# A change to a kernel

A Trainium2 kernel in raw Bass. Each change is traced through the code before it is run; then its result is given, and at the end why.

## The inputs

From the reference program:

~~~python
kernel_name = 'mk_gnn_preln_d1_gnn_r8_98e71b'
_drawn_inputs = setup_inputs
def setup_inputs(seed: int=0):
    np.random.seed(seed)
    _w = jnp.asarray
    def _rec_inputs():
        import jax
        import jax.numpy as jnp
        _gk = jax.random.key(seed)
        x = -0.0005121 + 1.001 * jax.random.normal(jax.random.fold_in(_gk, 1), (12500, 64), jnp.float32)
        _s = jax.random.randint(jax.random.fold_in(_gk, 2), (100000,), 0, 12500, jnp.int32)
        _d = jax.random.randint(jax.random.fold_in(_gk, 3), (100000,), 0, 12500, jnp.int32)
        _loop = jnp.arange(12500, dtype=jnp.int32)
        src = jnp.concatenate([_s, _d, _loop])
        dst = jnp.concatenate([_d, _s, _loop])
        _o = jnp.argsort(dst, stable=True)
        src = src[_o]
        dst = dst[_o]
        edge_weight1 = jax.random.uniform(jax.random.fold_in(_gk, 12), (212500, 1), jnp.float32, 0.0, 0.999999)
        return (x, src, dst, edge_weight1)
    x, src, dst, edge_weight1 = _rec_inputs()
    def _L0_gnn_setup():
        import jax, jax.numpy as jnp
        import numpy as np
        N_NODES = 6250
        N_EDGES = 100000
        NODE_NF = 64
        HIDDEN_NF = 128
        def _linear_params(key, fan_in, fan_out):
            kw, kb = jax.random.split(key)
            bound = 1.0 / np.sqrt(fan_in)
            W = jax.random.uniform(kw, (fan_in, fan_out), minval=-bound, maxval=bound, dtype=jnp.float32)
            b = jax.random.uniform(kb, (fan_out,), minval=-bound, maxval=bound, dtype=jnp.float32)
            return (W, b)
        key = jax.random.key(seed)
        ks = jax.random.split(key, 8)
        h = jax.random.normal(ks[0], (N_NODES, NODE_NF), dtype=jnp.float32)
        row = jax.random.randint(ks[1], (N_EDGES,), 0, N_NODES)
        col = jax.random.randint(ks[2], (N_EDGES,), 0, N_NODES)
        dist = jax.random.uniform(ks[3], (N_EDGES, 1), dtype=jnp.float32)
        eW1, eb1 = _linear_params(ks[4], 2 * NODE_NF + 1, HIDDEN_NF)
        eW2, eb2 = _linear_params(ks[5], HIDDEN_NF, HIDDEN_NF)
        nW1, nb1 = _linear_params(ks[6], HIDDEN_NF + NODE_NF, HIDDEN_NF)
        nW2, nb2 = _linear_params(ks[7], HIDDEN_NF, NODE_NF)
        return {'h': h, 'row': row, 'col': col, 'dist': dist, 'eW1': eW1, 'eb1': eb1, 'eW2': eW2, 'eb2': eb2, 'nW1': nW1, 'nb1': nb1, 'nW2': nW2, 'nb2': nb2}
    _L0_gnn_all = _L0_gnn_setup()
    _L0_gnn_in = {k: v for k, v in _L0_gnn_all.items() if k in ('eW1', 'eb1', 'eW2', 'eb2', 'nW1', 'nb1', 'nW2', 'nb2')}
    del _L0_gnn_all
    return {'x': x, 'src': src, 'dst': dst, 'edge_weight1': edge_weight1, 'L0_gnn_eW1': _L0_gnn_in['eW1'], 'L0_gnn_eb1': _L0_gnn_in['eb1'], 'L0_gnn_eW2': _L0_gnn_in['eW2'], 'L0_gnn_eb2': _L0_gnn_in['eb2'], 'L0_gnn_nW1': _L0_gnn_in['nW1'], 'L0_gnn_nb1': _L0_gnn_in['nb1'], 'L0_gnn_nW2': _L0_gnn_in['nW2'], 'L0_gnn_nb2': _L0_gnn_in['nb2']}
def setup_inputs(seed=0):
    import zlib
    import numpy as np
    out = dict(_drawn_inputs(seed))
    spreads = {}
    factors = {'edge_weight1': 43.543, 'L0_gnn_eb1': 2.706, 'L0_gnn_nb1': 4.602}
    for name, (base, spread) in spreads.items():
        noise = np.random.default_rng([zlib.crc32(name.encode()), seed]).standard_normal(out[name].shape)
        drawn = base * np.exp(spread * noise) if base else spread * noise
        out[name] = jnp.asarray(drawn.astype(out[name].dtype))
    for name, factor in factors.items():
        out[name] = (out[name] * factor).astype(out[name].dtype)
    return out
~~~

## The kernel

This version passes the check below. Parts that the changes do not touch are left out, as marked.

~~~python
import concourse.bass as bass
from concourse import mybir
from contextlib import ExitStack
N, NF, HF = 12500, 64, 128
E = 212500
P = 128
NB = (N + P - 1) // P
NPAD = NB * P
LAST = N - (NB - 1) * P
NBIN = NB + 1
C = 1664
LASTC = E - (P - 1) * C
GC = 4
SC = 32
NS = C // SC
LR = 2
R = 1 << LR
CHB = (SC * P + NBIN * (R - 1)) // (R * P) + 1
CH = CHB * P
CW = CHB * R
U = 4
NG = 469
# ... lines 23 to 28 stand in the diff
HC = SC // 2
def ge(eng, sem, val):
    if not isinstance(val, int) or val > 0:
        eng.wait_ge(sem, val)
def gnn(nc, x, src, dst, ew, eW1, eb1, eW2, eb2, nW1, nb1, nW2, nb2, out):
    fp32, bf16, i32, fp16 = mybir.dt.float32, mybir.dt.bfloat16, mybir.dt.int32, mybir.dt.float16
    ALU, ACT, AX = mybir.AluOpType, mybir.ActivationFunctionType, mybir.AxisListType
    ds = bass.ds
# ... lines 37 to 43 stand in the diff
        def sem(name):
            return ctx.enter_context(nc.semaphore(name))
        iof = sb("iof", [P, P], fp32)
        iob = sb("iob", [P, P], bf16)
        pidx = sb("pidx", [P, 1], fp32)
        identf = sb("identf", [P, P], fp32)
# ... lines 50 to 53 left out
        LD = sb("LD", [P, ND, P], bf16)
# ... lines 55 to 57 left out
        W1ab = sb("W1ab", [NF, 2, HF], fp32)
        c_bc = sb("c_bc", [P, HF], fp32)
        b2_bc = sb("b2_bc", [P, HF], fp32)
        msk = sb("msk", [P, 3], fp32)
        B2 = sb("B2", [P, U, HF], bf16)
        W2 = sb("W2", [HF, HF], fp32)
        eb1c = sb("eb1c", [HF, 1], fp32)
        nb1c = sb("nb1c", [HF, 1], fp32)
        nW1a = sb("nW1a", [NF, HF], fp32)
        nW1b = sb("nW1b", [HF, HF], fp32)
        nW2s = sb("nW2s", [HF, NF], fp32)
# ... lines 69 to 76 stand in the diff
            return BIG[:, a:a + n]
        VAL = part(0, 2 * C).rearrange("p (c w) -> p c w", w=2)
        SRC = part(2 * C, C).bitcast(i32)
        DST = part(3 * C, C).bitcast(i32)
        AO = [part(2 * C + k * GC * P, GC * P).rearrange("p (c a) -> p c a", a=P) for k in range(4)]
        o1 = 2 * C + 4 * GC * P
        BV = [part(o1 + k * 16 * CW, 16 * CW).rearrange("p (c v b) -> p c v b", v=2, b=CW) for k in range(2)]
        assert o1 + 32 * CW <= 4 * C
        o1 = 4 * C
        OHB = [part(o1 + k * 8 * CW, 8 * CW).rearrange("p (c b) -> p c b", b=CW) for k in range(2)]
        o1 += 16 * CW
        T32 = part(o1, C).bitcast(i32)
        AB = [part(o1 + k * GC * P, GC * P).rearrange("p (c a) -> p c a", a=P) for k in range(2)]
        o1 += 2 * GC * P
        OREC = o1
        REC = [part(o1 + k * CW * 4, CW * 4).bitcast(i32) for k in range(4)]
        o1 += 16 * CW
        HOT = SC * NBIN
        OHA = part(NPAD - HOT, HOT).bitcast(bf16)
        assert max(o1, 4 * C + 16 * CW + C) <= NPAD - HOT
        OHS = sb("OHS", [P, 2 * HOT], bf16)
        OH = [t.rearrange("p (u b r) -> p u b r", r=4, b=NBIN) for t in (OHA, OHS[:, :])]
        TWv = P3all[:, 0:2 * C].bitcast(fp32)
        BKN, LO = (P3all[:, a * C:(a + 1) * C] for a in (2, 3))
        NH = C // HC
        NQC = 4
        QC = C // NQC
        NF1 = NH // 8
        o1 = 4 * C
        HD = (NBIN + 15) // 16
        PLN = [P3all[:, o1 + j * (HD + 16) * QC:o1 + (j + 1) * (HD + 16) * QC] for j in range(2)]
        OA = [t[:, 0:HD * QC].rearrange("p (c h k) -> p c h k", h=HD, k=4) for t in PLN]
        OB = [t[:, HD * QC:].rearrange("p (l c) -> p l c", c=QC) for t in PLN]
# ... lines 110 to 116 left out
        CNT = scratch(HD, NH * 8).bitcast(fp16).rearrange("p (s l) -> p s l", l=16)
        SPREAD = scratch(HD, 8 * P).bitcast(fp16).rearrange("p (l b) -> p l b", b=P)
        PICK = scratch(4 * HD, 2 * HD).bitcast(fp16)[:, 0:4 * HD]
# ... lines 120 to 125 left out
        GA = sb("GA", [P, 4 * U * HF], fp32)
# ... lines 127 to 139 left out
        dd = ga([P, NS], fp32)
# ... lines 141 to 157 left out
        CB = 7
        NCH = NB // CB
# ... lines 160 to 164 left out
        b2s = XM[:, 0:3, :].rearrange("p a f -> p (a f)").bitcast(bf16).rearrange("p (q f) -> p q f", f=HF)
        b2r = SQ[:, 0:2, :].rearrange("p a f -> p (a f)")
        HT = [sb(f"HT{j}", [NF, CB * P], fp32) for j in range(2)]
        QS = [sb(f"QS{j}", [P, CB, HF], fp32) for j in range(2)]
        RS = [sb(f"RS{j}", [P, HF], fp32) for j in range(2)]
        RB = [sb(f"RB{k}", [P, U, 4], i32) for k in range(4)]
        G = [GA[:, k * HF:(k + 1) * HF] for k in range(4 * U)]
        OHb = [OHS[:, k * 512:(k + 1) * 512].rearrange("p (u a) -> p u a", a=P) for k in range(4)]
        OHT = [OHS[:, 2048 + k * 512:2048 + (k + 1) * 512] for k in range(2)]
# ... lines 174 to 177 left out
        F1 = E1 + E2
        IOJ = ED[:, 0:CH]
        IR = (NT + 15) // 16
        INI = ED[:, 3072:3072 + IR * 4].bitcast(i32)
        DCI = ED[:, CH:CH + NS * CHB].rearrange("p (s m) -> p s m", m=CHB)
        IOT = ED[:, 3584:3584 + NG]
        o1 = CH + NS * CHB
        MM = ED[:, o1:o1 + CH // 2].bitcast(bf16)
        MT = ED[:, o1 + CH // 2:o1 + CH // 2 + 256].bitcast(bf16)
# ... lines 187 to 193 stand in the diff
        s_x = [sem(f"s_x{j}") for j in range(2)]
# ... lines 195 to 203 stand in the diff
            return nc.values_load_multi_w_load_instructions(
                BT[0:1, ds(g * U, U)], engines=[engine], min_val=0, max_val=(NB - 1) * P,
                skip_runtime_bounds_check_because="BT is clipped to them when it is made")[1]
        block = ctx.enter_context(nc.Block())
        NU = 2 * SC // GC
        NR = NS // 2 * NU
# ... lines 210 to 215 left out
        when = {x: n for n, x in enumerate(x for x in map(step, range(NSLOT)) if x)}
# ... lines 217 to 219 left out
        def node_steps(parts):
            at = {}
            for q in range(NCH):
                t0 = 14 + 30 * q
                for name, off, f in parts:
                    if off is None:
                        for b in range(CB):
                            at.setdefault(t0 + 10 + 3 * b + name, []).append((f, q, b))
# ... lines 228 to 250 stand in the diff
            for t, a, sm in ((SRC, src, s["es"]), (DST, dst, s["ed"])):
                for r0, r1 in ((0, 112), (112, P - 1)):
                    e.dma_start(t[r0:r1, :], a[r0 * C:r1 * C].rearrange("(p c) -> p c", c=C)).then_inc(sm, 16)
                e.dma_start(t[P - 1:P, 0:LASTC], a[full:E].rearrange("(p c) -> p c", c=LASTC)).then_inc(sm, 16)
            e.wait_ge(s["ini"], 2)
            init_d = rec_d[0:16 * IR * P // R, :].rearrange("c (r w) -> (c r) w", w=4)
            for k in range(16):
                e.dma_start(init_d.rearrange("(a p r) w -> a p (r w)", a=16, p=P)[k], INI).then_inc(s["zero"], 16)
            for t, a in ((W1ab[:, 0, :], eW1[0:NF, :]), (W1ab[:, 1, :], eW1[NF:2 * NF, :]),
                         (c_bc[:, :], eW1[2 * NF:2 * NF + 1, :].broadcast_to([P, HF])),
                         (b2_bc[:, :], eb2.rearrange("(a n) -> a n", a=1).broadcast_to([P, HF])),
                         (W2[:, :], eW2), (eb1c[:, :], eb1.rearrange("(n a) -> n a", a=1)),
                         (nb1c[:, :], nb1.rearrange("(n a) -> n a", a=1)),
                         (nW1a[:, :], nW1[0:NF, :]), (nW1b[:, :], nW1[NF:NF + HF, :]), (nW2s[:, :], nW2),
                         (nb2_bc[:, :], nb2.rearrange("(a n) -> a n", a=1).broadcast_to([P, NF]))):
                e.dma_start(t, a).then_inc(s["w"], 16)
            def load_x(t, c0, nb, sm):
                rows = x[c0 * P:min(N, (c0 + nb) * P), :]
                k = rows.shape[0] // P
                e.dma_start(t[:, 0:k, :], rows[0:k * P, :].rearrange("(b p) f -> p b f", p=P)).then_inc(sm, 16)
                if k < nb:
                    e.dma_start(t[0:LAST, k, :], rows[k * P:, :]).then_inc(sm, 16)
            for q in range(NCH):
                ge(e, s["xm"], q - 1)
                if q == NCH - 1:
                    e.wait_ge(s["ms"], 4)
                load_x(XC[q % 2], q * CB, CB, s_x[q % 2])
                if q:
                    stage_out(e, q - 1)
            stage_out(e, NCH - 1)
# ... lines 281 to 283 left out
            def load_rec(i, k):
                g = i * 4 + k
                ge(e, s["st"], g - 3)
                ge(e, s["oh"], g - 3)
                e.dma_start(RB[k][:, :, :], rg[:, ds(g, 1), :, :].rearrange("p a u w -> p (a u) w"))\
                 .then_inc(s_rec[k], 16)
            for k in range(4):
                load_rec(0, k)
            with e.Fori(1, NG // 4) as i:
                for k in range(4):
                    load_rec(i, k)
# ... lines 295 to 309 stand in the diff
            e.memset(DST[:, LASTC:C], 0).then_inc(s["ms"], 1)
            e.memset(TWv[:, LASTC:C], 0.0).then_inc(s["ms"], 1)
            e.iota(iof[:, :], pattern=[[1, P]], base=0, channel_multiplier=0,
                   allow_small_or_imprecise_dtypes=True).then_inc(s["io"], 1)
            e.iota(pidx[:, :], pattern=[[0, 1]], base=0, channel_multiplier=1,
                   allow_small_or_imprecise_dtypes=True).then_inc(s["io"], 1)
            e.memset(ones[:, :], 1.0).then_inc(s["io"], 1)
            e.memset(onesf[:, :], 1.0).then_inc(s["io"], 1)
            e.memset(onef[:, :], 1.0).then_inc(s["io"], 1)
            iv = INI.rearrange("p (r w) -> p r w", w=4)
            e.memset(INI, 0).then_inc(s["cst"], 1)
            e.wait_ge(s["cst"], 1)
            e.memset(iv.bitcast(fp32)[:, :, 0:1], -1.0).then_inc(s["ini"], 1)
            e.iota(iv[:, :, 1:2], pattern=[[1, IR], [0, 1]], base=0, channel_multiplier=97).then_inc(s["ini"], 1)
            for t, pat, b0, cm in ((SI[:, :], [[CH, NS]], TRASH, 0), (DCI, [[CH // 2, NS], [P, CHB]], TRASH // 2, 1),
                                   (IOT, [[1, NG]], 0, 0), (IOJ, [[1, CH]], 0, 0), (IO4[:, :, :], [[1, NBIN], [0, 4]], 0, 0)):
                e.iota(t, pattern=pat, base=b0, channel_multiplier=cm,
                       allow_small_or_imprecise_dtypes=True).then_inc(s["io"], 1)
            e.wait_ge(s["zero"], 16 * 16)
            def rowhot(v):
                e.wait_ge(s["ps"], v // NU + 1)
                ge(e, s["so"], v - 3)
                o = v % NU * GC
                e.tensor_scalar(AO[v % 4][:, 0, :], iof[:, :], AF[v // NU % 2][:, o:o + 1], None, ALU.is_equal)\
                 .then_inc(s["a0"], 1)
            def scatter(q, c):
                if c == 0:
                    e.wait_ge(s["rec"], q + 1)
                else:
                    e.wait_ge(s["a1"], min(NR, 8 * q + 10 + c))
                e.indirect_dma_start(rec_d, bass.IndirectOffsetOnAxis(ap=IDX[q % 4][:, c:c + 1], axis=0),
                                     REC[q % 4][:, c * R * 4:(c + 1) * R * 4], None).then_inc(s[f"scat{q % 4}"], 16)
            for v in range(8 * (NS + 1) + 11):
                if v < NR and v % 2 == 0:
                    rowhot(v)
                for q, c in ((v // 8 - 1, v % 8 - 3), (v // 8 - 2, v % 8 + 5)):
# ... lines 346 to 352 stand in the diff
                    if u == 0:
                        ge(e, s["z1"], g - 3)
                        e.wait_ge(s_rec[k], i * 16 + 16)
                        e.sem_inc(s["gt"], 1)
                    e.indirect_dma_start(G[k * U + u], None, q_d,
                                         bass.IndirectOffsetOnAxis(ap=RB[k][:, u, 1:2], axis=0))\
# ... lines 359 to 361 left out
            with e.Fori(1, NG // 4) as i:
                for k in range(4):
                    gather(i, k)
            for k in range(NG % 4):
                gather(NG // 4, k)
        @block.vector
        def _(e):
            own = [0]
            def link(ins):
                own[0] += 1
                ins.then_inc(s_v, 1)
                e.wait_ge(s_v, own[0])
            def mark(ins):
                own[0] += 1
                ins.then_inc(s_v, 1)
                return own[0]
            e.wait_ge(s["io"], 5)
# ... lines 379 to 381 left out
            e.tensor_tensor(PICK, identf[0:4 * HD, 0:4 * HD], PICK, ALU.subtract).then_inc(s["pk"], 1)
# ... lines 383 to 387 left out
            for k in range(ND):
                ins = e.scalar_tensor_tensor(out=LD[:, k, :], in0=identf[:, :], scalar=float(1 << (POSB + k)),
                                             in1=Ls[:, :], op0=ALU.mult, op1=ALU.add)
            ins.then_inc(s["cm"], 1)
            e.wait_ge(s["es"], 48)
            for q in range(NQC):
                cs = slice(q * QC, (q + 1) * QC)
# ... lines 395 to 402 left out
                for b in range(16):
                    ins = e.tensor_scalar(OB[q % 2][:, b, :], LO[:, cs], float(b), None, ALU.is_equal)
                ins.then_inc(s["o1"], 1)
# ... lines 406 to 410 left out
            e.sem_inc(s["sp"], 1)
# ... lines 412 to 422 left out
            e.wait_ge(s["io"], 10)
            def onehot(b):
# ... lines 425 to 427 left out
                e.tensor_tensor(OH[i % 2][:, u:u + 2, :, :], iota_b, bk, ALU.is_equal).then_inc(s["o2"], 1)
            for b in range(LEAD):
                onehot(b)
            e.wait_ge(s["hc"], 1)
# ... lines 432 to 436 left out
            e.sem_inc(s["cc"], 1)
            e.wait_ge(s["lb"], 1)
# ... lines 439 to 443 left out
            e.sem_inc(s["dq"], 1)
            FIN = (NS - 1).bit_length() % 2
            def values():
                e.wait_ge(s["ed"], 48)
# ... lines 448 to 450 left out
            def block_tiles():
# ... lines 452 to 463 left out
                e.sem_inc(s["tl"], 1)
            def addresses():
                link(e.tensor_tensor(dl[:, :], gA[FIN][:, :], lbT[:, :], ALU.subtract))
                e.wait_ge(s["tb"], 1)
# ... lines 468 to 471 left out
                e.wait_ge(s["io"], 9)
                link(e.scalar_tensor_tensor(out=dl[:, :], in0=SI[:, :], scalar=cl[:, 2:3], in1=dl[:, :],
                                            op0=ALU.mult, op1=ALU.add))
                e.sem_inc(s["df"], 1)
            def differences():
                e.wait_ge(s["df"], 2)
# ... lines 478 to 482 left out
            def ranks(i, u):
                e.wait_ge(s["p2"], when[i, u] + 1)
                e.tensor_reduce(POS[i % 2].rearrange("p (r u) -> p r u", u=NU)[:, :, u],
                                banks[i % 2][:, 0:4 * NBIN].rearrange("p (b r) -> p r b", r=4),
                                axis=AX.X, op=ALU.max).then_inc(s["tt"], 1)
            def places(i):
                k = i % 2
                e.wait_ge(s["tt"], when[i, NU - 1] + 1)
# ... lines 491 to 497 left out
                e.tensor_tensor(BF[k][:, :], i2[:, :], i3[:, :], ALU.add).then_inc(s["ps"], 1)
# ... lines 499 to 512 left out
            def records(q):
# ... lines 514 to 516 left out
                rec = REC[k].rearrange("p (b w) -> p b w", w=4)
# ... lines 518 to 520 left out
                e.wait_ge(s["dd"], q + 1)
                m0 = mark(e.tensor_reduce(dsum[:, :], banks[4][:, 0:3 * CHB].rearrange("p (m k) -> p m k", k=3),
                                          axis=AX.X, op=ALU.add))
                e.tensor_copy(rec[:, :, 2:3].bitcast(fp32), z[:, CW:2 * CW].rearrange("p (b w) -> p b w", w=1))\
                 .then_inc(s["up"], 1)
# ... lines 526 to 530 left out
                e.scalar_tensor_tensor(out=IDX[k][:, :], in0=dsum[:, :], scalar=0.5, in1=DCI[:, q, :],
                                       op0=ALU.mult, op1=ALU.add).then_inc(s["dr"], 1)
                e.wait_ge(s_v, m2)
                e.tensor_scalar(rec[:, :, 0:1].bitcast(fp32), shi[:, :].rearrange("p (b w) -> p b w", w=1), -1.0,
                                None, ALU.add).then_inc(s["rec"], 1)
            def tile_blocks(k, half):
                if half == 0:
                    if k:
                        link(e.tensor_scalar(cl[:, 6:7], cl[:, 6:7], -float(NG), None, ALU.add))
                    e.tensor_scalar(MT[0:NB, 0:NG], IOT[0:NB, :],
                                    cl[0:NB, 6:7], None, ALU.is_ge).then_inc(s["m"], 1)
                else:
                    e.wait_ge(s["mb"], k + 1)
                    link(e.tensor_scalar(BT[0:1, k * NG:(k + 1) * NG], banks[0][0:1, 0:NG],
                                         float(NB - 1), float(HF), ALU.min, ALU.mult))
                    e.sem_inc(s["bt"], 1)
            def bc(t):
                return t.rearrange("p (b f) -> p b f", f=1).broadcast_to([P, CB, NF])
            def norm1(q, _):
# ... lines 550 to 556 left out
                if q == NCH - 3:
                    e.memset(X[:, CB - 1, :], 0.0).then_inc(s["ms"], 1)
                link(e.tensor_tensor(SQ[:, :, :], XM[:, :, :], XM[:, :, :], ALU.mult))
                link(e.tensor_reduce(st[:, 2, :], SQ[:, :, :], axis=AX.X, op=ALU.add))
                e.tensor_scalar(st[:, 2, :], st[:, 2, :], 1.0 / NF, EPS, ALU.mult, ALU.add).then_inc(s["var"], 1)
# ... lines 562 to 573 left out
            def rest2(q, b):
# ... lines 575 to 577 left out
                e.tensor_tensor(P3[2][:, o:o + HF], RS[B % 2][:, :],
                                P3[1][:, o:o + HF], ALU.subtract).then_inc(s["p3"], 1)
# ... lines 580 to 623 left out
            e.memset(AGG[:, OREC:NPAD], 0.0).then_inc(s["ad"], 1)
            def build(g, k, n):
# ... lines 626 to 628 left out
                for u in range(U):
                    ins = e.tensor_scalar(OHb[k][:, u, :], iob[:, :], RB[k][:, u, 0:1].bitcast(fp32),
                                          None, ALU.is_equal)
                ins.then_inc(s["oh"], 1)
            def weigh(i, k):
                for u in range(U):
                    e.wait_ge(s_g[k * U + u], i * 16 + 16)
                    ins = e.scalar_tensor_tensor(out=G[k * U + u], in0=c_bc[:, :],
                                                 scalar=RB[k][:, u, 2:3].bitcast(fp32),
                                                 in1=G[k * U + u], op0=ALU.mult, op1=ALU.add)
                ins.then_inc(s["st"], 1)
            def add(g, k):
                e.wait_ge(s["ap"], g + 1)
                vs = blocks(g, mybir.EngineType.DVE)
                for u, v in enumerate(vs):
                    e.wait_ge(s["ad"], g * U + (u + 1))
                    e.tensor_tensor(AGG[:, ds(v, P)], banks[6 + k % 2][:, u * P:(u + 1) * P],
                                    AGG[:, ds(v, P)], ALU.add).then_inc(s["ad"], 1)
            build(0, 0, 0)
            for k in range(4):
                build(k + 1, (k + 1) % 4, (k + 1) // 4)
                weigh(0, k)
                if k >= 2:
                    add(k - 2, k - 2)
            with e.Fori(1, NG // 4 - 1) as i:
                for k in range(4):
                    build(i * 4 + (k + 1), (k + 1) % 4, i + (k + 1) // 4)
                    weigh(i, k)
                    add(i * 4 + (k - 2), k % 4)
            for g in range(4 * (NG // 4 - 1), NG):
                if g + 1 < NG:
                    build(g + 1, (g + 1) % 4, (g + 1) // 4)
                weigh(g // 4, g % 4)
# ... lines 662 to 687 stand in the diff
            def warm():
                e.matmul(banks[7][:, :], ones[:, :],
                         ones[:, :].rearrange("p (a b) -> p a b", a=1).broadcast_to([P, 4, P]), start=True, stop=True)
            for k in range(20):
                warm()
            ring = (0, 1, 3, 5, 6, 7)
            def tally(h):
                q, f = h // (NH // NQC), h // 8
                if h % (NH // NQC) == 0:
                    e.wait_ge(s["o1"], q + 1)
                if h % 8 == 0:
                    ge(e, s["sm"], f - 5)
                for m in range(4):
                    c = HC * h - q * QC + m * 4
                    last = e.matmul(banks[ring[f % 6]][0:4 * HD, h % 8 * 64:h % 8 * 64 + 64],
# ... lines 703 to 705 left out
                if h % 8 == 7:
                    last.then_inc(s["f1"], 1)
                elif h % (NH // NQC) == NH // NQC - 1:
                    last.then_inc(s["oq"], 1)
            def pick(f):
                e.wait_ge(s["sm"], f + 1)
                ge(e, s["cs"], f - 1)
                v = SUMS[f % 2].rearrange("p (a j) -> p a j", j=4)
                for j in range(4):
                    last = e.matmul(banks[4 - f % 2 * 2][0:HD, 0:P], PICK.rearrange("p (h j) -> p j h", j=4)[:, j, :], v[:, :, j],
                                    start=(j == 0), stop=(j == 3))
                last.then_inc(s["rr"], 1)
            e.wait_ge(s["pk"], 1)
# ... lines 719 to 723 left out
            e.wait_ge(s["cs"], NF1)
            e.wait_ge(s["sp"], 1)
            for l in range(16):
                last = e.matmul(banks[2][:, 0:NH], SPREAD[:, l, :], CNT[:, :, l], start=(l == 0), stop=(l == 15))
            last.then_inc(s["hc"], 1)
            e.wait_ge(s["cc"], 1)
            e.matmul(banks[3][:, 0:NS], Lf[:, :], ccT[:, :], start=True, stop=True).then_inc(s["lb"], 1)
            e.wait_ge(s["cm"], 1)
            def ladder(i, u):
                z = banks[i % 2][:, 0:4 * NBIN]
                oh = OH[i % 2].rearrange("p u b r -> p u (b r)")
                e.wait_ge(s["o2"], 8 * i + u // 2 + 1)
                if u or i >= 2:
                    e.wait_ge(s["tt"], when[(i, u - 1) if u else (i - 2, NU - 1)] + 1)
                if u == 0:
                    e.wait_ge(s["lbb"], 4 * i + 4)
                    e.matmul(z, onesf[:, :], DG[:, :],
                             start=True, stop=False, skip_group_check=True).then_inc(s["bi"], 1)
# ... lines 742 to 745 left out
                e.matmul(z, LD[:, min(u, ND - 1), :], oh[:, u, :], start=False, stop=(u == NU - 1), skip_group_check=True)\
                 .then_inc(s["p2"], 1)
            def place(v):
# ... lines 749 to 751 left out
                e.wait_ge(s["bv"], v // 2 + 1)
                e.wait_ge(s["a0"], v // 2 + 1)
                e.wait_ge(s["a1"], v + 1)
                for k in range(GC):
                    last = e.matmul(banks[2 + q % 2][:, 0:2 * CW], AO[v % 4][:, k, :],
                                    BV[v // 2 % 2][:, v % 2 * GC + k, :, :].rearrange("p v b -> p (v b)"),
                                    start=(v % 8 == 0 and k == 0), stop=(v % 8 == 7 and k == GC - 1))
                last.then_inc(s["so"], 1)
            def chunks(q):
                e.wait_ge(s["mm"], 2 * q + 2)
                ge(e, s["dr"], q)
                for m in range(CHB):
                    last = e.matmul(banks[4][:, 3 * m:3 * m + 3], MM[0:NBIN, m * P:(m + 1) * P], dd3[0:NBIN, q, :],
                                    start=True, stop=True)
                last.then_inc(s["dd"], 1)
            def flip(q, hb):
# ... lines 768 to 774 left out
                for b in range(4 * hb, min(CB, 4 * hb + 4)):
                    last = e.matmul(banks[5][0:NF, (b - 4 * hb) * P:(b - 4 * hb + 1) * P],
                                    H[q % 2][:, b, :], identf[:, :], start=True, stop=True)
                last.then_inc(s["t1"] if hb else s["hd"], 1)
# ... lines 779 to 786 left out
            for t in range(NR + OFF + 3):
# ... lines 788 to 790 left out
                if t == 1:
                    e.wait_ge(s["tl"], 1)
                    e.matmul(banks[4][:, 0:1], Lf[:, :], cl[:, 4:5], start=True, stop=True).then_inc(s["tb"], 1)
                if t < OFF and step(t):
                    warm()
                if t == 3:
                    e.wait_ge(s["df"], 1)
                    e.matmul(banks[3][:, 0:NS], DM[:, :], dl[:, :], start=True, stop=True).then_inc(s["df"], 1)
# ... lines 799 to 802 left out
                if NSLOT < t <= NSLOT + 12 and (t - NSLOT - 1) % 3 == 0:
                    k = (t - NSLOT - 1) // 3
                    e.wait_ge(s["m"], k + 1)
                    e.matmul(banks[0][0:1, 0:NG], ones[0:NB, 0:1],
                             MT[0:NB, 0:NG],
                             start=True, stop=True).then_inc(s["mb"], 1)
                for f, q, b in node.get(t, ()):
                    f(q, b)
            def mA(g, k):
                e.wait_ge(s["oh"], g + 1)
                ge(e, s["oT"], g - 1)
                tp = TPb[k % 2]
                for u in range(U):
                    last = e.transpose(tp[:, u * P:(u + 1) * P], OHb[k][:, u, :], identb[:, :])
                last.then_inc(s["tp"], 1)
            def mB(g, k):
                vs = blocks(g, mybir.EngineType.PE)
                e.wait_ge(s["oT"], g + 1)
                e.wait_ge(s["st"], g + 1)
                ge(e, s["e1"], g - 1)
                for u, v in enumerate(vs):
                    z = banks[2 + k % 2][:, u * P:(u + 1) * P]
                    e.matmul(z, G[k * U + u], identf[:, :], is_transpose=True, start=True, stop=False)
                    for q in range(3):
                        last = e.matmul(z, P3[q][:, ds(v, HF)], OHT[k % 2][:, u * P:(u + 1) * P],
                                        start=False, stop=(q == 2))
                last.then_inc(s["z1"], 1)
            def mC(g, k):
                e.wait_ge(s["e1"], g + 1)
                ge(e, s["e2"], g - 1)
                z = banks[4 + k % 2]
                e.matmul(z[:, :], ones[:, :], B2[:, :, :].rearrange("p a b -> p (a b)"), start=True, stop=False)
                for u in range(U):
                    last = e.matmul(z[:, u * HF:(u + 1) * HF], E1[k % 2][:, u * P:(u + 1) * P], W2[:, :],
                                    start=False, stop=(u == U - 1))
                last.then_inc(s["z2"], 1)
            def mD(g, k):
                e.wait_ge(s["e2"], g + 1)
                e.wait_ge(s["of"], g + 1)
                ge(e, s["ad"], (g - 1) * U + 1)
                for u in range(U):
                    last = e.matmul(banks[6 + k % 2][:, u * P:(u + 1) * P], E2[k % 2][:, u * HF:(u + 1) * HF],
                                    OHf[k][:, u, :], start=True, stop=True)
                last.then_inc(s["ap"], 1)
# ... lines 847 to 866 stand in the diff
                mC(g - 1, (g - 1) % 4)
                mB(g, g % 4)
            mD(NG - 2, (NG - 2) % 4)
# ... lines 870 to 901 stand in the diff
            e.wait_ge(s["es"], 48)
            ewf = ew.rearrange("n a -> (n a)")
            for r0, r1 in ((0, 112), (112, P - 1)):
                e.dma_start(TWv[r0:r1, :], ewf[r0 * C:r1 * C].rearrange("(p c) -> p c", c=C)).then_inc(s["edc"], 16)
            e.dma_start(TWv[P - 1:P, 0:LASTC], ewf[full:E].rearrange("(p c) -> p c", c=LASTC)).then_inc(s["edc"], 16)
            def sums(f):
                e.wait_ge(s["f1"], f + 1)
                ge(e, s["rr"], f - 1)
                e.activation(SUMS[f % 2], banks[(0, 1, 3, 5, 6, 7)[f % 6]][0:4 * HD, :], ACT.Copy).then_inc(s["sm"], 1)
            def cnt(f):
                e.wait_ge(s["rr"], f + 1)
                e.activation(CNT[:, 8 * f:8 * f + 8, :].rearrange("p s l -> p (s l)"), banks[4 - f % 2 * 2][0:HD, 0:P],
                             ACT.Copy).then_inc(s["cs"], 1)
            def base(i):
                e.wait_ge(s["dq"], 1)
                ge(e, s["bi"], i)
                for r in range(4):
                    e.activation(DG[:, :].rearrange("p (b r) -> p b r", r=4)[:, :, r], identf[:, 0:NBIN], ACT.Copy,
                                 scale=lbR[:, 4 * i + r:4 * i + r + 1]).then_inc(s["lbb"], 1)
            def away(v):
                e.wait_ge(s["ps"], v // NU + 1)
                ge(e, s["a1"], v - 1)
                o = v % NU * GC
                for k in range(v % 2 == 0, GC):
                    ins = e.activation(AB[v % 2][:, k, :], iof[:, :], ACT.Abs,
                                       bias=AFn[v // NU % 2][:, o + k:o + k + 1])
                ins.then_inc(s["ab"], 1)
            def rowhot(v):
                e.wait_ge(s["ab"], v + 1)
                ge(e, s["so"], v - 3)
                k = int(v % 2 == 0)
                e.activation(AO[v % 4][:, k:GC, :], AB[v % 2][:, k:GC, :], ACT.Relu, scale=-1.0, bias=onesf[:, 0:1])\
                 .then_inc(s["a1"], 1)
            def chunksign(q, h):
# ... lines 936 to 938 left out
                e.activation(MM[0:NBIN, c], IOJ[0:NBIN, c], ACT.Sign, bias=lbn[0:NBIN, q:q + 1]).then_inc(s["mm"], 1)
# ... lines 940 to 942 left out
            def tohT(q, hb):
                if hb == 0 and q >= 2:
                    e.wait_ge(s_hq[q % 2], 32 * (q // 2))
# ... lines 946 to 949 left out
                e.activation(HT[q % 2][:, hb * 512:hb * 512 + n], banks[5][0:NF, 0:n], ACT.Copy).then_inc(s["ht"], 1)
            def split1(q, b):
# ... lines 952 to 956 left out
                e.activation(QS[q % 2][:, b, :], z[:, HF:2 * HF], ACT.Copy).then_inc(s["qc"], 1)
            def split2(q, b):
# ... lines 959 to 961 left out
                e.activation(P3[1][:, o:o + HF], RS[B % 2][:, :], ACT.Copy).then_inc(s["p2c"], 1)
# ... lines 963 to 970 left out
            e.wait_ge(s["edc"], 48)
            e.activation(VAL[:, :, 1:2], TWv.rearrange("p (c w) -> p c w", w=1), ACT.Copy).then_inc(s["vw"], 1)
# ... lines 973 to 984 left out
            def tcopy(g, k):
                e.wait_ge(s["tp"], g + 1)
                ge(e, s["z1"], g - 1)
                e.activation(OHT[k % 2], TPb[k % 2], ACT.Copy).then_inc(s["oT"], 1)
                ge(e, s["ap"], g - 3)
                e.activation(OHf[k], OHb[k], ACT.Copy).then_inc(s["of"], 1)
            def silu1(g, k):
                e.wait_ge(s["z1"], g + 1)
                ge(e, s["z2"], g - 1)
                e.activation(E1[k % 2], banks[2 + k % 2][:, :], ACT.Silu, bias=eb1c[:, :]).then_inc(s["e1"], 1)
            def silu2(g, k):
# ... lines 996 to 1022 stand in the diff
def kernel(**inputs):
    import numpy as _np
    import concourse.bacc as _bacc
    from concourse import mybir as _mybir
    from concourse.bass_utils import run_bass_kernel_spmd as _run
    nc = _bacc.Bacc("TRN2", target_bir_lowering=False, num_devices=1)
    arrays, args = {}, []
    for name in _INS:
        a = _np.ascontiguousarray(inputs[name])
        arrays[f"in_{name}"] = a
        args.append(nc.dram_tensor(f"in_{name}", a.shape, _mybir.dt.from_np(a.dtype), kind="ExternalInput").ap())
    out = nc.dram_tensor("out_0", (N, NF), _mybir.dt.float32, kind="ExternalOutput").ap()
    gnn(nc, *args, out)
    return _run(nc, [arrays], core_ids=[0]).results[0]["out_0"]
~~~

## The check

Each version is built for the chip and then run in the instruction-level simulator with its race detector on. The run must end, and the outputs must be finite and agree with the reference within bounds. A version can fail by a data race, a semaphore race, a deadlock, NaN or inf, wrong values, a read of memory that it has not written, or a refusal by the build. The simulator fills memory that was never written with NaN and refuses most reads of bytes that still belong to an earlier tile.

## Change 1, to the kernel above

~~~diff
--- before.py
+++ after.py
@@ -23,6 +23,9 @@
 NT = NG * U
 TRASH = NT * P // R
 CPT = P // R
+NFC = N // 512
+LASTF = (N - NFC * 512) // 4
+assert NFC * 512 + 4 * LASTF == N
 EPS = 1e-5
 POSB = 13
 ND = 24 - POSB
@@ -37,7 +40,8 @@
     rec_d = nc.dram_tensor("rec_d", (TRASH + NS * CH, R * 4), i32).ap()
     rows_d = rec_d[0:TRASH, :].rearrange("c (r w) -> (c r) w", w=4)
     q_d = nc.dram_tensor("q_d", (NPAD, HF), fp32).ap()
-    hT_d = nc.dram_tensor("hT_d", (NF, NPAD), fp32).ap()
+    hT_d = nc.dram_tensor("hT_d", (NF, NPAD + P), fp32).ap()
+    u_d = nc.dram_tensor("u_d", (HF, NPAD), fp32).ap()
     with ExitStack() as ctx:
         def sb(name, shape, dt):
             return ctx.enter_context(nc.sbuf_tensor(name, shape, dt))
@@ -69,8 +73,8 @@
         nb2_bc = sb("nb2_bc", [P, NF], fp32)
         P3all = sb("P3", [P, 3 * NPAD], bf16)
         P3 = [P3all[:, q * NPAD:(q + 1) * NPAD] for q in range(3)]
-        XA = P3all[:, 0:2 * NB * NF].bitcast(fp32).rearrange("p (b f) -> p b f", f=NF)
-        HA = P3all[0:NF, 2 * NB * NF:2 * NB * NF + 2 * NPAD].bitcast(fp32)
+        XA = P3all[:, 0:2 * NFC * 4 * NF].bitcast(fp32).rearrange("p (c f) -> p c f", f=4 * NF)
+        UA = P3all[:, 2 * NFC * 4 * NF:2 * NFC * 4 * NF + 2 * NPAD].bitcast(fp32)
         BIG = sb("BIG", [P, NPAD], fp32)
         AGG = BIG
         def part(a, n):
@@ -187,7 +191,10 @@
         assert o1 + CH // 2 + 256 <= 3072
         banks = [ctx.enter_context(nc.psum_tensor(f"bk{i}", [P, 512], fp32)) for i in range(8)]
         TPb = [banks[k][:, :].bitcast(bf16)[:, 0:512] for k in range(2)]
-        names = ("es sp bt pk oq sm cs rr hc fb cst io w ms ed edc o1 f1 cc lb tl tb df dq m mb o2 p2 tt lbb bi cm vw ps bv a0 ab a1 so mm dd dr up rec "
+        HU = HT[0][:, 0:P]
+        US = QS[0][:, 0, :]
+        XL = GA[:, 0:4 * NF]
+        names = ("hl um uc us fa es sp bt pk oq sm cs rr hc fb cst io w ms ed edc o1 f1 cc lb tl tb df dq m mb o2 p2 tt lbb bi cm vw ps bv a0 ab a1 so mm dd dr up rec "
                  "xm sq h t1 ht pq p1 r1 p2c p3 qc fin htd qd ini scat0 scat1 scat2 scat3 "
                  "gt oh st ad tp z1 z2 ap oT of e1 e2 zero var rt hd fz fu fo fd outs one").split()
         s = {n: sem("s_" + n) for n in names}
@@ -195,9 +202,11 @@
         s_hq = [sem(f"s_hq{j}") for j in range(2)]
         s_rec = [sem(f"s_rec{k}") for k in range(4)]
         s_g = [sem(f"s_g{k}") for k in range(4 * U)]
-        QB = 12
-        NQ = (NB + QB - 1) // QB
+        QC3 = 3
+        NQ = NFC // QC3 + 1
+        assert NFC % QC3 == 0
         s_fx = [sem(f"s_fx{k}") for k in range(NQ)]
+        s_fy = [sem(f"s_fy{k}") for k in range(NQ)]
         s_v = sem("s_v")
         NW = 12
         def blocks(g, engine):
@@ -228,23 +237,23 @@
                     else:
                         at.setdefault(t0 + off, []).append((f, q, None))
             return at
-        nchunk = [min(4, NB - 4 * q) for q in range((NB + 3) // 4)]
         full = (P - 1) * C
         def stage_out(e, q):
             e.wait_ge(s["ht"], 2 * (q + 1))
             e.dma_start(hT_d[:, q * CB * P:(q + 1) * CB * P], HT[q % 2][:, :]).then_inc(s_hq[q % 2], 16)
+            if q == NCH - 1:
+                e.dma_start(hT_d[:, NPAD:NPAD + P], HT[q % 2][:, 0:P]).then_inc(s_hq[q % 2], 16)
             e.wait_ge(s["qc"], CB * (q + 1))
             e.dma_start(q_d[q * CB * P:(q + 1) * CB * P, :].rearrange("(b p) f -> p b f", p=P),
                         QS[q % 2][:, :, :]).then_inc(s_hq[q % 2], 16)
         def store(e, q):
-            a, b = q * QB, min(NB, (q + 1) * QB)
-            e.wait_ge(s["fo"], min(len(nchunk), (b + 3) // 4))
-            rows = out[a * P:min(N, b * P), :]
-            k = rows.shape[0] // P
-            e.dma_start(rows[0:k * P, :].rearrange("(b p) f -> p b f", p=P), XA[:, a:a + k, :])\
-             .then_inc(s["outs"], 16)
-            if k < b - a:
-                e.dma_start(rows[k * P:, :], XA[0:LAST, a + k, :]).then_inc(s["outs"], 16)
+            e.wait_ge(s["fo"], min(NFC + 1, QC3 * (q + 1)))
+            if q < NQ - 1:
+                e.dma_start(out[q * QC3 * 512:(q + 1) * QC3 * 512, :].rearrange("(c p j) f -> p c (j f)", p=P, j=4),
+                            XA[:, q * QC3:(q + 1) * QC3, :]).then_inc(s["outs"], 16)
+            else:
+                e.dma_start(out[NFC * 512:N, :].rearrange("(p j) f -> p (j f)", j=4), XL[0:LASTF, :])\
+                 .then_inc(s["outs"], 16)
         @block.sync
         def _(e):
             e.wait_ge(s["ms"], 3)
@@ -295,15 +304,26 @@
             for k in range(NG % 4):
                 load_rec(NG // 4, k)
             e.wait_ge(s["z1"], NG)
-            for j in range(2):
-                e.wait_ge(s_hq[j], 32 * (NCH // 2))
+            e.wait_ge(s["us"], 16 * NB)
+            def load_u(q):
+                a, b = q * QC3 * 512, min(NPAD, (q + 1) * QC3 * 512)
+                e.dma_start(UA[:, a:b], u_d[:, a:b]).then_inc(s_fx[q], 16)
+            def load_nodes(q):
+                if q < NQ - 1:
+                    e.dma_start(XA[:, q * QC3:(q + 1) * QC3, :],
+                                x[q * QC3 * 512:(q + 1) * QC3 * 512, :].rearrange("(c p j) f -> p c (j f)", p=P, j=4))\
+                     .then_inc(s_fy[q], 16)
+                else:
+                    e.dma_start(XL[0:LASTF, :], x[NFC * 512:N, :].rearrange("(p j) f -> p (j f)", j=4))\
+                     .then_inc(s_fy[q], 16)
+            load_u(0)
             for q in range(NQ):
-                a, b = q * QB, min(NB, (q + 1) * QB)
-                e.dma_start(HA[:, a * P:b * P], hT_d[:, a * P:b * P]).then_inc(s_fx[q], 16)
-                load_x(XA[:, a:b, :], a, b - a, s_fx[q])
+                if q + 1 < NQ:
+                    load_u(q + 1)
+                load_nodes(q)
             for q in range(NQ):
                 store(e, q)
-            e.wait_ge(s["outs"], 16 * (NQ + 1))
+            e.wait_ge(s["outs"], 16 * NQ)
         @block.gpsimd
         def _(e):
             e.memset(SRC[:, LASTC:C], NB * P).then_inc(s["ms"], 1)
@@ -346,7 +366,7 @@
                     if 0 <= q < NS and 0 <= c < CHB:
                         scatter(q, c)
             e.wait_ge(s_hq[0], 32 * (NCH // 2))
-            e.wait_ge(s_hq[1], 32 * (NCH // 2))
+            e.wait_ge(s_hq[1], 32 * (NCH // 2) + 16)
             def gather(i, k):
                 g = i * 4 + k
                 for u in range(U):
@@ -662,26 +682,34 @@
                 add(g - 2, (g - 2) % 4)
             for g in (NG - 2, NG - 1):
                 add(g, g % 4)
+            def chunk(c):
+                return (XA[:, c, :], P) if c < NFC else (XL[0:LASTF, :], LASTF)
             def bias(q):
-                a, b = q * QB, min(NB, (q + 1) * QB)
-                e.wait_ge(s_fx[q], 32 + 16 * (b == NB))
-                for lo, hi, rows in ((a, min(b, NB - 1), P), (NB - 1, b, LAST)):
-                    if lo < hi:
-                        nbb = nb2_bc[0:rows, :].rearrange("p (a f) -> p a f", a=1).broadcast_to([rows, hi - lo, NF])
-                        e.tensor_tensor(XA[0:rows, lo:hi, :], XA[0:rows, lo:hi, :], nbb, ALU.add).then_inc(s["fb"], 1)
-            for q in range(NQ):
-                bias(q)
-            for q, nb in enumerate(nchunk):
-                e.wait_ge(s["fu"], q + 1)
-                a = 4 * q
-                e.wait_ge(s["fb"], min(NQ, (a + nb - 1) // QB + 1) + (a + nb == NB))
-                z = banks[4 + q % 3][:, 0:nb * NF].rearrange("p (b f) -> p b f", f=NF)
-                full_b = nb - (a + nb == NB)
-                if full_b:
-                    ins = e.tensor_tensor(XA[:, a:a + full_b, :], z[:, 0:full_b, :], XA[:, a:a + full_b, :], ALU.add)
-                if full_b < nb:
-                    ins = e.tensor_tensor(XA[0:LAST, NB - 1, :], z[0:LAST, full_b, :], XA[0:LAST, NB - 1, :], ALU.add)
-                ins.then_inc(s["fo"], 1)
+                e.wait_ge(s_fy[q], 16)
+                if q < NQ - 1:
+                    t, rows, k = XA[:, q * QC3:(q + 1) * QC3, :].rearrange("p c (j f) -> p (c j) f", f=NF), P, 4 * QC3
+                else:
+                    t, rows, k = XL[0:LASTF, :].rearrange("p (j f) -> p j f", f=NF), LASTF, 4
+                e.tensor_tensor(t, t, nb2_bc[0:rows, :].rearrange("p (a f) -> p a f", a=1).broadcast_to([rows, k, NF]),
+                                ALU.add).then_inc(s["fb"], 1)
+            def hidden(c):
+                w = 512 if c < NFC else 4 * LASTF
+                e.wait_ge(s["fz"], c + 1)
+                e.wait_ge(s_fx[c // QC3], 16)
+                u = UA[:, c * 512:c * 512 + w]
+                e.tensor_tensor(u, banks[c % 4][:, 0:w], u, ALU.add).then_inc(s["fa"], 1)
+            def finish(c):
+                t, rows = chunk(c)
+                e.wait_ge(s["fu"], c + 1)
+                e.wait_ge(s["fb"], c // QC3 + 1)
+                e.tensor_tensor(t, banks[4 + c % 3][0:rows, 0:4 * NF], t, ALU.add).then_inc(s["fo"], 1)
+            for c in range(NFC + 3):
+                if c <= NFC:
+                    hidden(c)
+                if c >= 2:
+                    if (c - 2) % QC3 == 0:
+                        bias((c - 2) // QC3)
+                    finish(c - 2)
         @block.tensor
         def _(e):
             e.wait_ge(s["io"], 5)
@@ -847,20 +875,33 @@
             e.wait_ge(s["p3"], NB)
             e.wait_ge(s["qc"], NB)
             e.wait_ge(s["bt"], 4)
+            def node_part(i):
+                e.wait_ge(s["hl"], i * 16 + 16)
+                ge(e, s["uc"], i)
+                e.matmul(banks[0][:, 256:256 + P], nW1a[:, :], HU, start=True, stop=True).then_inc(s["um"], 1)
             for k in range(4):
+                if k == 2:
+                    e.wait_ge(s["uc"], 1)
                 mA(k, k)
                 if k >= 2:
                     mD(k - 2, k - 2)
                 if k >= 1:
                     mC(k - 1, k - 1)
                 mB(k, k)
-            with e.Fori(1, NG // 4) as i:
-                for k in range(4):
-                    g = i * 4 + k
-                    mA(g, k)
-                    mD(i * 4 + (k - 2), (k - 2) % 4)
-                    mC(i * 4 + (k - 1), (k - 1) % 4)
-                    mB(g, k)
+                if k == 0:
+                    node_part(0)
+            for lo, hi in ((1, NB), (NB, NG // 4)):
+                with e.Fori(lo, hi) as i:
+                    for k in range(4):
+                        g = i * 4 + k
+                        if k == 2 and hi == NB:
+                            e.wait_ge(s["uc"], i + 1)
+                        mA(g, k)
+                        mD(i * 4 + (k - 2), (k - 2) % 4)
+                        mC(i * 4 + (k - 1), (k - 1) % 4)
+                        mB(g, k)
+                        if k == 0 and hi == NB:
+                            node_part(i)
             for g in range(4 * (NG // 4), NG):
                 mA(g, g % 4)
                 mD(g - 2, (g - 2) % 4)
@@ -870,32 +911,25 @@
             mC(NG - 1, (NG - 1) % 4)
             mD(NG - 1, (NG - 1) % 4)
             e.wait_ge(s["ad"], NT + 1)
-            def inner(q):
-                nb = nchunk[q]
-                a = 4 * q
-                for r0 in range(a // QB, (a + nb - 1) // QB + 1):
-                    e.wait_ge(s_fx[r0], 32 + 16 * (r0 == NQ - 1))
-                ge(e, s["fd"], q - 3)
-                z = banks[q % 4][:, 0:nb * P]
-                warm()
-                e.matmul(z, nW1b[:, :], AGG[:, q * 512:q * 512 + nb * P], start=True, stop=False)
-                warm()
-                e.matmul(z, nW1a[:, :], HA[:, q * 512:q * 512 + nb * P], start=False, stop=True).then_inc(s["fz"], 1)
-            def outer(r):
-                e.wait_ge(s["fd"], r + 1)
-                ge(e, s["fo"], r - 2)
-                warm()
-                warm()
-                for b in range(nchunk[r]):
-                    last = e.matmul(banks[4 + r % 3][:, b * NF:(b + 1) * NF], F1[r % 4][:, b * P:(b + 1) * P],
+            def inner(c):
+                w = 512 if c < NFC else 4 * LASTF
+                ge(e, s["fa"], c - 3)
+                e.matmul(banks[c % 4][:, 0:w], nW1b[:, :], AGG[:, c * 512:c * 512 + w], start=True, stop=True)\
+                 .then_inc(s["fz"], 1)
+            def outer(c):
+                w, rows = (512, P) if c < NFC else (4 * LASTF, LASTF)
+                e.wait_ge(s["fd"], c + 1)
+                ge(e, s["fo"], c - 2)
+                hid = F1[c % 4][:, 0:w].rearrange("p (n j) -> p j n", j=4)
+                for j in range(4):
+                    last = e.matmul(banks[4 + c % 3][0:rows, j * NF:(j + 1) * NF], hid[:, j, :],
                                     nW2s[:, :], start=True, stop=True)
                 last.then_inc(s["fu"], 1)
-            nq = len(nchunk)
-            for q in range(0, nq + 2, 2):
-                for r in range(q, min(q + 2, nq)):
-                    inner(r)
-                for r in range(max(q - 2, 0), min(q, nq)):
-                    outer(r)
+            for c in range(NFC + 3):
+                if c <= NFC:
+                    inner(c)
+                if c >= 2:
+                    outer(c - 2)
         @block.scalar
         def _(e):
             e.wait_ge(s["ms"], 3)
@@ -996,27 +1030,45 @@
                 e.wait_ge(s["z2"], g + 1)
                 ge(e, s["ap"], g - 1)
                 e.activation(E2[k % 2], banks[4 + k % 2][:, :], ACT.Silu).then_inc(s["e2"], 1)
+            def load_h(i):
+                e.dma_start(HU, hT_d[:, ds(i * P, P)]).then_inc(s["hl"], 16)
+            def node_part(i):
+                e.wait_ge(s["um"], i + 1)
+                ge(e, s["us"], i * 16)
+                e.activation(US, banks[0][:, 256:256 + P], ACT.Copy).then_inc(s["uc"], 1)
+                e.wait_ge(s["uc"], i + 1)
+                e.dma_start(u_d[:, ds(i * P, P)], US).then_inc(s["us"], 16)
+                load_h(i + 1)
             e.wait_ge(s["w"], 16 * 11)
+            e.wait_ge(s_hq[0], 32 * (NCH // 2))
+            e.wait_ge(s_hq[1], 32 * (NCH // 2) + 16)
+            load_h(0)
             for k in range(4):
                 tcopy(k, k)
                 if k:
                     silu2(k - 1, k - 1)
                 silu1(k, k)
-            with e.Fori(1, NG // 4) as i:
-                for k in range(4):
-                    g = i * 4 + k
-                    tcopy(g, k)
-                    silu2(i * 4 + (k - 1), (k - 1) % 4)
-                    silu1(g, k)
+                if k == 0:
+                    node_part(0)
+            for lo, hi in ((1, NB), (NB, NG // 4)):
+                with e.Fori(lo, hi) as i:
+                    for k in range(4):
+                        g = i * 4 + k
+                        tcopy(g, k)
+                        silu2(i * 4 + (k - 1), (k - 1) % 4)
+                        silu1(g, k)
+                        if k == 0 and hi == NB:
+                            node_part(i)
             for g in range(4 * (NG // 4), NG):
                 tcopy(g, g % 4)
                 silu2(g - 1, (g - 1) % 4)
                 silu1(g, g % 4)
             silu2(NG - 1, (NG - 1) % 4)
-            for q, nb in enumerate(nchunk):
-                e.wait_ge(s["fz"], q + 1)
-                ge(e, s["fu"], q - 3)
-                e.activation(F1[q % 4][:, 0:nb * P], banks[q % 4][:, 0:nb * P], ACT.Silu, bias=nb1c[:, :])\
+            for c in range(NFC + 1):
+                w = 512 if c < NFC else 4 * LASTF
+                e.wait_ge(s["fa"], c + 1)
+                ge(e, s["fu"], c - 3)
+                e.activation(F1[c % 4][:, 0:w], UA[:, c * 512:c * 512 + w], ACT.Silu, bias=nb1c[:, :])\
                  .then_inc(s["fd"], 1)
 _INS = ["x", "src", "dst", "edge_weight1", "L0_gnn_eW1", "L0_gnn_eb1", "L0_gnn_eW2", "L0_gnn_eb2",
         "L0_gnn_nW1", "L0_gnn_nb1", "L0_gnn_nW2", "L0_gnn_nb2"]
~~~

### Trace

**Step 1. Hunks, in diff order.**
- Constants NFC, LASTF.
- `hT_d` gains P columns; new DRAM `u_d`.
- XA becomes `[P, 24, 256]` and HA gives way to UA `[P, NPAD]`, both in P3all.
- Aliases HU (HT[0]), US (QS[0]), XL (GA); semaphores hl, um, uc, us, fa.
- NQ/QC3 replace QB; `s_fy` is added.
- `stage_out` gets a third DMA for the last q; `store` is rewritten; `nchunk` goes.
- Sync: final loads are rewritten, outs total changes.
- GpSimd: the s_hq[1] total is 16 higher.
- Vector: bias, hidden, finish.
- Tensor: node_part into bank 0, split Fori, new inner and outer.
- Scalar: load_h, node_part, split Fori, silu reads UA.

**Step 2. Shapes.** NFC = 12500//512 = 24; LASTF = 212/4 = 53; 12288 + 212 = 12500. NQ = 24/3 + 1 = 9. XA covers 2·24·256 = 12288 bf16 columns; UA covers 12288 to 12288 + 25088 = 37376; P3all has 37632. Both fit and do not overlap. Bank slices reach 512 fp32 at most, one bank.

**Step 3. hT_d and its extra columns.** `load_h(i + 1)` at i = 97 reads columns 12544 to 12672. Are they written? `stage_out` at q = 13 sends `HT[1][:, 0:P]` into `hT_d[:, NPAD:NPAD + P]`, exactly those. s_hq[1] then totals 7·32 + 16 = 240. GpSimd and Scalar both wait for 32·7 + 16 = 240 and 224 for s_hq[0], the full totals. `tohT` for q = 13 waits for 192, and the three q = 13 increments come only after `ht` reaches 28, later than that wait. No partial count can satisfy either.

**Step 4. HU and US reuse.** QS[0] is last read by the stage_out(12) DMAs, counted in s_hq[0] = 224; HT[0]'s last reader is a `pq` matmul, which comes before the `qc` of 91 that stage_out(12) waits for ahead of its second DMA. Scalar waits for that before `load_h(0)`. HU is `[64, 128]` and US is `[128, 128]`, which match nW1a.T @ HU. nW1a reaches SBUF under `s["w"]`; Scalar waits for 176 (11 DMAs) before load_h(0), and Tensor's `hl` wait inherits that order.

**Step 5. The node_part ring.** Trip i = 0: Tensor waits hl 16, matmul, um = 1. Scalar waits um 1, copies, uc = 1, waits uc 1, stores US, then issues load_h(1). HU is overwritten only after um, when the matmul has completed. Trip i = 1: Tensor waits hl 32 and uc 1; Scalar waits us 16 before rewriting US, so the previous store has finished reading. Trip 97: hl 1568, um 98, us 1552. Since load_h(i + 1) is issued only after um = i + 1, which required hl = 16i + 16, one load is in flight at a time; the us wait does the same for stores. The last load raises hl to 1584, has no waiter, and HU is not touched afterwards. The copy-to-DMA order within Scalar has an explicit uc wait, so nothing rests on queue order.

**Step 6. Does bank 0 collide?** TPb[0] is the first 256 fp32 columns; node_part writes 256 to 384, disjoint bytes but the same bank. The Trainium skill's PSUM page says two engines in one bank and quadrant collide whatever the address, so order is needed both ways. Tensor: node_part(i) follows `mB(4i)`, which waits `oT` ≥ 4i + 1, so tcopy(4i) has finished reading bank 0. Scalar's copy waits um. Tensor's next bank 0 write is mA at k = 2, preceded by `e.wait_ge(s["uc"], i + 1)`; mA at k = 1 uses bank 1. The prologue has the same wait with 1. At i = 97 uc 98 is waited at k = 2, so the second loop needs none. Vector's earlier bank 0 reads in tile_blocks end before bt = 4. Both orders are carried by a wait. `start=True` clears bits in bank 0, but no accumulation is open there.

**Step 7. Can the edge loop hang?** Scalar at k = 0: tcopy(4i), silu2(4i-1), silu1(4i), node_part. Tensor at k = 0: mA, mD, mC, mB, node_part, then k = 1: mA, mD(4i-1), mC(4i), mB(4i+1). mD(4i-1) needs e2 = 4i and mC(4i) needs e1 = 4i + 1, both issued before Scalar's node_part. mB(4i+1) needs tcopy(4i+1), after Scalar's node_part, which needs um, already issued ahead. The k = 2 wait needs uc from that same node_part. No cycle appears. Loop bounds 1..98 and 98..117 continue the old 1..117.

**Step 8. Final loads.** Sync waits z1 ≥ 469, so every P3 read by mB and every read of G is complete, then `us` ≥ 1568 = 16·98, so all of u_d has landed. UA, XA and XL are written after this. XL is G[0] and G[1], last used at g = 468, covered by z1. u_d column slices: q = 8 gives 12288 to 12544, and all 98 blocks were written. Each s_fx and s_fy entry gets one DMA, and each wait is 16.

**Step 9. Final pipeline.** Tensor starts after ad = NT + 1, so earlier bank users are done. inner(c) waits fa ≥ c − 3: hidden(c − 4) has read bank c%4. outer(c) waits fo ≥ c − 2: finish(c − 3) has read bank 4 + c%3. The silu waits fu ≥ c − 3: outer(c − 4) has read F1[c%4]. Middle trip c = 10: inner(10) waits fa 7; outer(8) waits fd 9, hence fa 9 from hidden(8), issued before. Vector runs hidden(10) then finish(8); inner(10) precedes outer(8) on Tensor, so no cycle. The last trip, c = 26, runs outer(24) and finish(24); bias(8) occurs at c − 2 = 24. fb reaches 9, and finish(24) waits 24//3 + 1 = 9. The removed s_fx wait of inner moves to hidden, the only consumer of UA's load. ACT reads UA only after fa.

**Step 10. Node order.** `hid[:, j, :]` takes columns 4n + j, so output partition n, slot j is node 512c + 4n + j. XA's `(c p j) f -> p c (j f)` puts that same node there, in load and store. The tail has n < 53 in bank, XL and out. The stride of 4 is a free-dimension step on a legal SBUF operand. Summing nW1a·h from u_d with nW1b·agg before bias nb1c reproduces the old two-matmul sum. Each Vector add has one PSUM input.

**Step 11. Output and leftovers.** `store` waits fo up to min(25, 3(q+1)); outs total is 9·16, one DMA per store. Semaphores number about 133, under the 256 on the core, of which some are reserved. Whether left-out lines mention HA or nchunk is not shown. Unwritten padding in u_d is not consumed: reads stop at column 12500.

**Step 12. Weighing.** No fault was found. The riskiest access is node_part's matmul into bank 0 beside the TPb[0] transposes; `e.wait_ge(s["uc"], i + 1)` before mA at k = 2 closes one side and mB's oT wait the other. Residual doubt lies in the builder's treatment of the second Fori and of the first one's dynamic DMAs on the Scalar queue. The forecast is a pass.

Verdict before the run: it passes the check (chance of passing: 85 in 100).

### Result

The version failed with a semaphore race.

~~~text
SemaphoreRace: The program ends on core 0 but no engine of the core is ordered after these semaphore increments. Wait for each on core 0 before the program ends (a plain Pool drain also waits for Pool's own DMAs):
  semaphore $100 s_hl: Activation (I-20889) (incremented it to 1584)
~~~

## Trying a fix

Step 5 reports the fact behind the message but takes it as harmless: `load_h(i + 1)` at i = 97 is the 99th load and raises `s_hl` to 16 · 99 = 1584, while Tensor's last wait is 1568. Some engine must wait for 1584; Sync, beside its `us` wait, delays no edge work.

~~~diff
--- before.py
+++ after.py
@@ -306,4 +306,5 @@
             e.wait_ge(s["z1"], NG)
             e.wait_ge(s["us"], 16 * NB)
+            e.wait_ge(s["hl"], 16 * (NB + 1))
             def load_u(q):
                 a, b = q * QC3 * 512, min(NPAD, (q + 1) * QC3 * 512)
~~~

Sync now waits for all 99 loads, 1584 in all, before the final loads, so the last increment has an engine ordered after it. All of them are issued inside Scalar's first loop, which needs nothing from Sync's final part, so the wait can be met. Of the other new totals, `us` 1568, `uc` 98, `fa` 25 and `outs` 144 already have waiters. What remains is a fault that the first message hid. Chance of passing: 88 in 100.

The patched version passed the check.

The run confirms that a wait for the full `hl` total clears the message; the patched version was not run on a chip. The wait cures the fault and gives up only a little freedom of Sync's final loads. Beside the `outs` wait it would hold none back. "All of them are issued inside Scalar's first loop" is false: `load_h(0)` and `load_h(1)` precede it, and the other 97 are inside.

## Why change 1 failed

The deciding rule shows in the message: some engine must be ordered after each DMA's increment before the program ends. That nobody reads the loaded bytes is no exemption. Before the change neither `hl` nor this ring existed: Sync loaded HA from `hT_d` in its final part, and `inner` waited for the whole count of each `s_fx`.

On a chip, harm looks unlikely (not run). The printed code never uses HU after that load. The load is issued at trip 97, with the remaining edge groups and the whole final pipeline behind it, and the Trainium skill's DMA page puts a transfer's fixed cost near 2 µs. That page also wants a DMA semaphore at 0 on first use, which a straggling increment would upset, but this margin makes that improbable.

The trace in hindsight. Step 5 went wrong at its close. It had the total and the missing waiter, and then treated the absence of a later use of HU as sufficient, assuming without checking that an unawaited DMA may outlive every wait in the program. Step 12 repeated this with "No fault was found."

The printed code gave the contrast. Sync ends with `e.wait_ge(s["outs"], 16 * NQ)`, and `us`, the ring's other new DMA counter, is awaited to its full 16·98 by `e.wait_ge(s["us"], 16 * NB)`. Listing the total increments against the largest wait for each new semaphore singles out `hl` of the ring's two new DMA counters. Step 3 had even established that the extra `hT_d` columns exist to feed this surplus load.

Step 11 also slipped, without effect on the result, in "Unwritten padding in u_d is not consumed: reads stop at column 12500": all 98 blocks of `u_d` are written, as Step 8 says, and `load_u(8)` reads up to column 12544; only the compute reads of UA stop at 12500. Step 10's "Each Vector add has one PSUM input" is loose too: the adds in `hidden` and `finish` have one, and the add in `bias` has none, which is within the limit of one all the same. The 133 semaphores of Step 11 and the `s_hq` totals of 224 and 240 in Step 3 hold on recount.

To carry over. When a change adds DMAs, compare each of their semaphores' final total with the largest wait on it: some engine must be ordered after the last increment before the program ends, by a wait or, for Pool's own DMAs, by a plain Pool drain. A prefetch one past the last trip is no exception, even if nobody reads its data.
